# A change to a kernel

A Trainium2 kernel in raw Bass. Each change is traced through the code before it is run; then its result is given, and at the end why.

## The inputs

The reference program's inputs, by name, type and shape:

~~~text
x: float32 [2, 1024, 256]
ctx_1024: float32 [2, 77, 256]
mask_BxS2_bk0: bool [2, 77]
mask_Bx1xS2_if1: int32 [2, 1, 77]
L0_xattn_g1: float32 [256]
L0_xattn_b1: float32 [256]
L0_xattn_g2: float32 [256]
L0_xattn_b2: float32 [256]
L0_xattn_Wq: float32 [256, 1024]
L0_xattn_Wkv: float32 [256, 2048]
L0_xattn_Wout: float32 [1024, 256]
L0_ffn_gate_w: float32 [8, 256]
L0_ffn_expert_bias: float32 [8]
L0_ffn_w_up: float32 [8, 352, 256]
L0_ffn_w_down: float32 [8, 256, 352]
L0_ffn_shared_w_up: float32 [352, 256]
L0_ffn_shared_w_down: float32 [256, 352]
L1_xattn_Wq: float32 [256, 256]
L1_xattn_Wk: float32 [256, 256]
L1_xattn_Wv: float32 [256, 256]
L1_xattn_Wo: float32 [256, 256]
L1_ffn_w_gate: float32 [768, 256]
L1_ffn_w_up: float32 [768, 256]
L1_ffn_w_down: float32 [256, 768]
~~~

## The kernel

This version passes the check below. Parts that the changes do not touch are left out, as marked.

~~~python
from contextlib import ExitStack
import concourse.bass as bass
from concourse import mybir
ALU = mybir.AluOpType
ACT = mybir.ActivationFunctionType
AX = mybir.AxisListType
F32 = mybir.dt.float32
F32R = mybir.dt.float32r
BF16 = mybir.dt.bfloat16
I32 = mybir.dt.int32
U8 = mybir.dt.uint8
RMAX = bass.bass_isa.ReduceOp.max
ds = bass.ds
P = 128
B = 2
S = 1024
C = 77
CP = C + 1
D = 256
KT = D // P
NT = B * S // P
TB = 512
NTB = B * S // TB
EPS = 1e-5
MASKED = -1e30
# ... lines 26 to 37 stand in the diff
    with ExitStack() as stack:
        al = Alloc(nc, stack, "load")
        x_in = al.sem("x_in")
        ident_zero = al.sem("ident_zero")
        block = stack.enter_context(nc.Block())
        @block.sync
        def _(sp):
# ... lines 45 to 50 left out
        def _(pool):
# ... lines 52 to 55 left out
def norm_phase(nc, tag, x, ident, yt, yh, yl, twice=None):
    with ExitStack() as stack:
        al = Alloc(nc, stack, tag)
# ... lines 59 to 77 left out
        if twice:
# ... lines 79 to 82 left out
            ct = al.sb("ct", [P, KT, B, CP])
            pct = al.ps("pct", [P, KT, B, CP])
        block = stack.enter_context(nc.Block())
        rounds = 2 if twice else 1
        G = NT // 2
        if twice:
            @block.sync
            def _(sp):
# ... lines 91 to 94 left out
        def _(dve):
            nc.vector.memset(eps[:, :], EPS).then_inc(eps_set, 1)
            def moments(src, rows, n, first, count, done):
                with dve.Fori(0, count) as t:
                    nc.vector.bn_stats(stats[0:rows, ds(t + first, 1), :], src[0:rows, ds(t, 1), :]).then_inc(stats_done, 1)
# ... lines 100 to 104 left out
                nc.vector.reciprocal(r, r).then_inc(rstd_done, 1)
                dve.wait_ge(rstd_done, n)
            def normalise(dst, src, rows, first, count):
                with dve.Fori(0, count) as t:
                    nc.vector.tensor_scalar(dst[0:rows, ds(t, 1), :], src[0:rows, ds(t, 1), :],
                                            mv[0:rows, ds(t + first, 1), 0:1], rstd[0:rows, ds(t + first, 1)],
                                            ALU.subtract, ALU.mult).then_inc(y_done, 1)
            moments(x, P, 1, 0, NT, 0)
            normalise(y, x, P, 0, NT)
            if twice:
                dve.wait_ge(par_in, 32)
                moments(c_in, C, 2, NT, B, NT)
                normalise(cn, c_in, C, NT, B)
# ... lines 118 to 120 left out
                normalise(y, y, P, 0, NT)
            if yh is not None:
                with dve.Fori(0, G) as g:
# ... lines 124 to 127 left out
                    nc.vector.tensor_tensor(yl[:, :, ds(g * 2 * P, 2 * P)], part,
                                            f32(yh[:, :, :])[:, :, ds(g * 2 * P, 2 * P)], ALU.subtract)
# ... lines 130 to 135 left out
        def _(act):
# ... lines 137 to 151 left out
            with act.Fori(0, G // 4) as q:
                for i in range(4):
                    act.wait_ge(turned, q * 4 + i + 1)
                    for k in range(KT):
                        dst = yt[:, k:k + 1, ds((q * 4 + i) * 2 * P, 2 * P)]
# ... lines 157 to 159 left out
                        else:
                            nc.scalar.activation(dst, ptr[i][:, k:k + 1, :], ACT.Copy).then_inc(yt_done, 1)
        @block.tensor
        def _(pe):
# ... lines 164 to 180 left out
H0, DH = 16, 64
INNER = H0 * DH
NKT = S // P + 1
def value_phase(nc, wkv, yh, yl, ctx_h, ctx_l, v_dram):
    with ExitStack() as stack:
        al = Alloc(nc, stack, "val")
# ... lines 187 to 199 left out
        block = stack.enter_context(nc.Block())
        TILES = NT + B
        @block.sync
        def _(sp):
# ... lines 204 to 217 left out
        def _(dve):
# ... lines 219 to 221 left out
            nc.vector.tensor_tensor(wl[:, :, :], raw[:, :, :], f32(wh[:, :, :]), ALU.subtract).then_inc(w_split, 1)
# ... lines 223 to 232 left out
        def _(act):
            with act.Fori(0, NT // 2) as g:
                for i in range(2):
                    act.wait_ge(mm_done, g * 2)
                    col = (g * 2 + i) * P
                    nc.scalar.activation(zs[i][:, 0, :, :], f32(yh[:, :, :])[:, :, ds(col, P)], ACT.Copy)
                    nc.scalar.activation(zs[i][:, 1, :, :], f32(yl[:, :, :])[:, :, ds(col, P)], ACT.Copy).then_inc(z_ready, 1)
                for i in range(2):
                    act.wait_ge(mm_done, g * 2 + i + 1)
                    act.wait_ge(stored[i], g * 16)
                    nc.scalar.activation(vs[i][:, TB:2 * TB], pv[i][1][:, :], ACT.Copy).then_inc(v_act, 1)
            for b in range(B):
                act.wait_ge(mm_done, NT + b + 1)
                act.wait_ge(stored[b], NT // 2 * 16)
                nc.scalar.activation(vs[b][0:C, TB:2 * TB], pv[b][1][0:C, :], ACT.Copy).then_inc(v_act, 1)
        @block.tensor
        def _(pe):
            pe.wait_ge(w_split, 2)
            def tile(i, rows, high, low):
                for n in range(2):
                    cols = slice(n * TB, (n + 1) * TB)
                    parts = [(z, w, k) for k in range(KT) for z, w in ((high, wh), (high, wl), (low, wh))]
                    for m, (z, w, k) in enumerate(parts):
                        last = pe.matmul(pv[i][n][0:rows, :], z(k), w[:, k, cols],
# ... lines 257 to 263 left out
                    tile(i, P, lambda k: zs[i][:, 0, k, :], lambda k: zs[i][:, 1, k, :])
            pe.wait_ge(v_act, NT)
            pe.wait_ge(v_dve, NT)
            for b in range(B):
                tile(b, C, lambda k: ctx_h[:, k, b, 0:C], lambda k: ctx_l[:, k, b, 0:C])
# ... lines 269 to 291 stand in the diff
    JOBS = len(flat)
    first_job = [sum(len(s) for u in plan[:j] for s in u) for j in range(UNITS)]
# ... lines 294 to 302 stand in the diff
        wh = al.sb("wh", [P, KT, 2, P], F32R)
# ... lines 304 to 316 stand in the diff
        ones = al.sb("ones", [P, DH])
        onesr = al.sb("onesr", [P, P], F32R)
        mx = al.sb("mx", [P, 8, 3])
        negmax = al.sb("negmax", [P, 8])
        maxrow = al.sb("maxrow", [8, P], F32R)
        mrow_u = al.sb("mrow_u", [1, B, C], U8)
        mcol_u = al.sb("mcol_u", [P, B], U8)
        mrow = al.sb("mrow", [1, B, 4, CP], F32R)
# ... lines 325 to 327 left out
        side = [al.ps(f"side{i}", [P, TB]) for i in range(SIDE_BANKS)]
        par_in = al.sem("par_in")
        wo_in = al.sem("wo_in")
        mask_in = al.sem("mask_in")
        init_pool = al.sem("init_pool")
        init_dve = al.sem("init_dve")
        wh_done = al.sem("wh_done")
        wl_done = al.sem("wl_done")
# ... lines 336 to 341 stand in the diff
        exp_done = al.sem("exp_done")
# ... lines 343 to 348 stand in the diff
        HALF = slice(0, DH)
        LOWER = slice(DH, P)
        rows_of = (HALF, LOWER)
        @block.sync
        def _(sp):
            for s, w in ((0, wq), (1, wkv)):
                src = w[:, 0:INNER].rearrange("(k p) n -> p k n", p=P)
                sp.dma_start(wraw[:, :, s, 0:INNER], src).then_inc(par_in, 16)
                sp.dma_start(wraw[:, :, s, INNER:INNER + P], src[:, :, INNER - P:INNER]).then_inc(par_in, 16)
            sp.dma_start(mrow_u[:, :, :], mask.rearrange("(o b) s -> o b s", o=1)).then_inc(mask_in, 16)
            sp.dma_start(mcol_u[0:C, :], mask_cols).then_inc(mask_in, 16)
            def load_values(b, pair):
                rows = v_dram[b * (NKT - 1):(b + 1) * (NKT - 1), :, ds(pair * P, P)]
                sp.dma_start(v[b][:, 0:NKT - 1, :], rows.rearrange("t p n -> p t n")).then_inc(v_in[b], 16)
                sp.dma_start(v[b][0:C, NKT - 1, :], v_dram[NT + b, 0:C, ds(pair * P, P)]).then_inc(v_in[b], 16)
            def row_of_maxima(n, slot):
                sp.wait_ge(side_done, n + 1)
# ... lines 366 to 381 stand in the diff
            with sp.Fori(0, PAIRS - 1) as p:
# ... lines 383 to 388 stand in the diff
                for h in range(2):
                    nc.gpsimd.memset(f32(q2[s][h][:, :]), 0.0)
                    nc.gpsimd.memset(f32(k2[s][h][:, :]), 0.0)
            nc.gpsimd.memset(acc[1][:, :, :], 1.0)
            nc.gpsimd.memset(ones[:, :], 1.0)
            nc.gpsimd.memset(wo[:, 0, :], 0.0).then_inc(init_pool, 1)
            pool.sem_inc(acc_done, PSLOTS)
            with pool.Fori(0, PAIRS) as p:
# ... lines 397 to 403 stand in the diff
                        pool.wait_ge(exp_done, n + 1 + 2)
                        slot = probs[(j * NKT + t) % PSLOTS]
                        if t == 1:
                            nc.gpsimd.tensor_tensor(a[:, :, :], probs[(j * NKT) % PSLOTS][:, :, :], slot[:, :, :],
                                                    ALU.add).then_inc(acc_done, 2)
                        else:
                            pool.wait_ge(acc_done, n + PSLOTS)
                            nc.gpsimd.tensor_tensor(a[0:rows, :, :], a[0:rows, :, :], slot[0:rows, :, :],
                                                    ALU.add).then_inc(acc_done, 1)
# ... lines 413 to 452 stand in the diff
                        act.wait_ge(pv_done, g + 1)
                        act.wait_ge(acc_done, g + 1)
                        src = sc[(j * NKT + t) % 2][0:rows, :, :]
                        dst = probs[(j * NKT + t) % PSLOTS][0:rows, :, :]
                        if t < NKT - 1:
# ... lines 458 to 473 stand in the diff
            nc.vector.memset(f32(onesr[:, :]), 1.0)
            nc.vector.memset(f32(mrow[:, :, :, :]), MASKED)
            nc.vector.memset(o_raw[:, :], 0.0).then_inc(init_dve, 1)
            dve.wait_ge(mask_in, 32)
            dve.wait_ge(init_dve, 1)
            for i in range(4):
                nc.vector.tensor_scalar(mrow[:, :, i, 0:C], mrow_u[:, :, :], 1.0, -MASKED, ALU.subtract, ALU.mult)
            nc.vector.tensor_scalar(mcol[0:C, :], mcol_u[0:C, :], 1.0, -MASKED, ALU.subtract,
                                    ALU.mult).then_inc(init_dve, 1)
            dve.wait_ge(init_pool, 1)
            for s in range(2):
                for h in range(2):
                    last = nc.vector.memset(f32(k2[s][h][DH:DH + 1, :]), 1.0)
            last.then_inc(init_dve, 1)
            def weights(n, p):
                dve.wait_ge(wh_done, n)
                for s in range(2):
                    last = nc.vector.scalar_tensor_tensor(
# ... lines 492 to 498 stand in the diff
                    nc.vector.tensor_reduce(mx[:, i // 2, i % 2:i % 2 + 1], bank[:, :], AX.X,
                                            ALU.max).then_inc(side_done, 1)
                elif kind == "cmax":
                    nc.vector.tensor_reduce(mx[:, 4 * i:4 * i + 4, 2],
# ... lines 503 to 542 stand in the diff
                    u = p * UNITS + j
                    was = (j - 1) % UNITS
# ... lines 545 to 562 stand in the diff
            pe.wait_ge(init_pool, 1)
            pe.wait_ge(init_dve, 3)
            pe.wait_ge(wl_done, 1)
            PARTS = ((wh, yh, ctx_h), (wh, yl, ctx_l), (wl, yh, ctx_h))
            def job(kind, i, slot, unit, kslot, pslot, units):
                bank = side[slot]
                b = unit // 2
                if kind in "qk":
                    s = 0 if kind == "q" else 1
                    m = 0
                    w = CP if kind == "k" and i == 2 else TB
                    for k in range(KT):
                        for wt, lat, con in PARTS:
                            if w == CP:
                                rhs = con[:, k, b, :]
                            else:
                                at = b * S + (unit % 2 if kind == "q" else i) * TB
                                rhs = lat[:, k, at:at + TB]
                            last = pe.matmul(bank[:, 0:w], wt[:, k, s, :], rhs, start=(m == 0), stop=(m == 5))
                            m += 1
                elif kind == "max":
                    h, tile = i // 8, (i // 2) % 4
                    last = pe.matmul(bank[:, :], q1[unit % 2][h][:, tile * P:(tile + 1) * P],
                                     k1[kslot][h][:, (i % 2) * TB:(i % 2 + 1) * TB], start=True, stop=True)
                elif kind == "cmax":
                    pe.matmul(bank[:, 0:4 * CP], onesr[0:1, :], mrow[0:1, b, :, :].rearrange("o t c -> o (t c)"),
                              start=True, stop=True, skip_group_check=True)
                    for tile in range(4):
                        last = pe.matmul(bank[:, tile * CP:(tile + 1) * CP],
                                         q1[unit % 2][i][:, tile * P:(tile + 1) * P], k1[kslot][i][:, S:S + CP],
                                         start=False, stop=True, skip_group_check=True)
                elif kind == "turn":
                    pe.wait_ge(negmax_done, units)
                    last = pe.transpose(bank[0:8, 0:P], negmax[:, :], ident[:, :])
                elif kind == "sum":
                    pe.wait_ge(acc_done, units * NKT + PSLOTS)
# ... lines 599 to 605 stand in the diff
                                         wo[:, ds(pslot, 1), :], start=(tile == 0), stop=True, skip_group_check=True)
                return last
            def scores(j, t):
                rows = P if t < NKT - 1 else CP - 1
                dst = sc[(j * NKT + t) % 2]
                for h in range(2):
                    for m, (kk, qq) in enumerate(((k1, q1), (k2, q2))):
                        last = pe.matmul(dst[0:rows, h, :], kk[j // 2][h][:, t * P:t * P + rows], qq[j % 2][h][:, :],
                                         start=(m == 0), stop=(m == 1))
                last.then_inc(sc_ready, 1)
            def values(j, t):
                rows = P if t < NKT - 1 else C
                pr = probs[(j * NKT + t) % PSLOTS]
                for h in range(2):
                    last = pe.matmul(po[rows_of[h], :], v[j // 2][0:rows, t, rows_of[h]], pr[0:rows, h, :],
                                     start=(t == 0), stop=(t == NKT - 1), skip_group_check=True)
                last.then_inc(pv_done, 1)
            for n, (kind, i) in enumerate(prologue):
# ... lines 624 to 630 stand in the diff
            with pe.Fori(0, PAIRS) as p:
                n = 0
                for j in range(UNITS):
                    u = p * UNITS + j
                    def scores_of(t):
                        g = u * NKT + t
                        pe.wait_ge(exp_done, g + 1)
                        scores(j, t)
                    pe.wait_ge(row_in, u * 32 + 32)
                    scores_of(0)
                    for t in range(NKT):
# ... lines 642 to 648 stand in the diff
                                unit = i
                                if j == 2:
                                    pe.wait_ge(wl_done, p + 2)
                            elif kind == "k":
                                unit = 2 * ((j // 2 + 1) % 2)
# ... lines 654 to 660 stand in the diff
                                pslot, units = (j - 1) % 2, u
                            elif kind == "out":
                                pslot, units = (p if j == 0 else p + 1), u
                            job(kind, i, n % SIDE_BANKS, unit, kslot, pslot, units).then_inc(side_ready, 1)
# ... lines 665 to 676 stand in the diff
E = 8
HID = 352
HT = (HID + P - 1) // P
HR = [min(P, HID - i * P) for i in range(HT)]
LOW_ROW = 32
def experts_phase(nc, gate_w, bias, w_up, w_down, s_up, s_down, rank_c, pick_c, yt, yh, yl, x, ident):
    with ExitStack() as stack:
        al = Alloc(nc, stack, "moe")
# ... lines 685 to 738 left out
        block = stack.enter_context(nc.Block())
        @block.sync
        def _(sp):
            for dst, src in ((gate_raw[:, :, :], gate_w.rearrange("(k p) e -> p k e", p=P)),
                             (bias_row[:, :], bias.rearrange("(o e) -> o e", o=1)),
                             (rank[:, :], rank_c), (pick_raw[:, :, :], pick_c)):
                sp.dma_start(dst, src).then_inc(gate_in, 16)
# ... lines 746 to 754 left out
        def _(pool):
# ... lines 756 to 761 left out
        def _(act):
            for i in range(NTB):
                act.wait_ge(logit_ready, i + 1)
                nc.scalar.activation(logits[:, i * TB:(i + 1) * TB], pg[i][0:E, :], ACT.Copy).then_inc(logit_done, 1)
# ... lines 766 to 768 left out
            for k in range(KT):
                nc.scalar.activation(up[:, k, :, :], up_raw[:, k, :, :], ACT.Copy).then_inc(cast_up, 1)
            for i in range(NTB):
                act.wait_ge(wturned, i + 1)
                nc.scalar.activation(wrow[0:E, i * TB:(i + 1) * TB], pg[i][0:E, :], ACT.Copy).then_inc(w_high, 1)
            with act.Fori(0, NTB) as tb:
                for pos in range(E + 1):
                    e = pos - 1
                    for i in range(HT):
# ... lines 778 to 780 left out
                        dst = s_hidden if pos == 0 else hidden[e % 2]
                        nc.scalar.activation(dst[0:HR[i], i, :], pup[i][0:HR[i], :], ACT.Relu).then_inc(relu_done, 1)
        @block.vector
        def _(dve):
            steps = 0
            def link(instruction):
# ... lines 787 to 789 left out
                dve.wait_ge(chain, steps)
# ... lines 791 to 793 left out
            nc.vector.tensor_tensor(gate_l[:, :, :], gate_raw[:, :, :], f32(gate_h[:, :, :]),
                                    ALU.subtract).then_inc(gate_split, 1)
            dve.wait_ge(sh_in, 16 * (HT + 1))
            link(nc.vector.tensor_copy(sup_h[:, :, :], sup_raw[:, :, :]))
            nc.vector.tensor_tensor(sup_l[:, :, :], sup_raw[:, :, :], f32(sup_h[:, :, :]),
                                    ALU.subtract).then_inc(sh_split, 1)
# ... lines 800 to 819 left out
            nc.vector.tensor_tensor(weight[:, :, :], weight[:, :, :], score[:, :, :], ALU.mult).then_inc(chosen, 1)
            for i in range(NTB):
                dve.wait_ge(w_high, i + 1)
                cols = slice(i * TB, (i + 1) * TB)
                nc.vector.tensor_tensor(wrow[LOW_ROW:LOW_ROW + E, cols], pg[i][0:E, :], f32(wrow[0:E, cols]),
                                        ALU.subtract).then_inc(w_low, 1)
            def weigh(tb, e):
                dve.wait_ge(bc_ready, tb * E + (e + 1))
                dve.wait_ge(up_ready, tb * ((E + 1) * HT) + e * HT)
                nc.vector.tensor_tensor(routed[e % 2][:, :, :], yt[:, :, ds(tb * TB, TB)],
                                        pw[e % 2][:, :].unsqueeze(1).to_broadcast([P, KT, TB]),
                                        ALU.mult).then_inc(in_ready, 1)
            def square(tb, pos):
# ... lines 833 to 835 left out
                nc.vector.tensor_tensor(t[0:HR[2], 2, :], t[0:HR[2], 2, :], t[0:HR[2], 2, :],
                                        ALU.mult).then_inc(sq_done, 1)
            with dve.Fori(0, NTB) as tb:
# ... lines 839 to 844 left out
                for i in range(2):
                    dst = x[:, ds(tb * 4 + 2 * i, 2), :].rearrange("p t d -> p (t d)")
# ... lines 847 to 849 left out
        def _(pe):
# ... lines 851 to 875 left out
            def upward(tb, pos):
                if pos:
                    pe.wait_ge(in_ready, tb * E + pos)
                for i in range(HT):
                    cols = slice(i * P, i * P + HR[i])
# ... lines 881 to 918 left out
def narrow_attention_phase(nc, ctx_dram, mask, wq, wk, wv, wo, head_c, vw_dram, yh, yl, x, ident):
    with ExitStack() as stack:
        al = Alloc(nc, stack, "nar")
# ... lines 922 to 960 left out
        norm_done = al.sem("norm_done")
# ... lines 962 to 969 left out
        def _(sp):
# ... lines 971 to 984 left out
        def _(pool):
            with pool.Fori(0, B) as b:
                for i in range(TILES):
# ... lines 988 to 990 left out
                    nc.gpsimd.tensor_tensor(p[:, :, :], p[:, :, :],
                                            tot[i % 2][:, :].unsqueeze(2).to_broadcast([P, H1, C]),
                                            ALU.mult).then_inc(norm_done, 1)
        @block.scalar
        def _(act):
            act.wait_ge(ct_turned, 1)
            nc.scalar.activation(ct[:, :, :, :], ps[:, 0, 0:KT * B * C].rearrange("p (k b c) -> p k b c", k=KT, b=B),
                                 ACT.Copy).then_inc(ct_done, 1)
            for i in range(4):
                dst = (kt, vt)[i // 2]
                act.wait_ge(kv_ready, i + 1)
                nc.scalar.activation(dst[:, i % 2, :, :], ps[:, i, 0:B * C].rearrange("p (b c) -> p b c", b=B),
                                     ACT.Copy).then_inc(kv_done, 1)
            for n in range(B * H1):
                act.wait_ge(vw_ready, n + 1)
                nc.scalar.activation(vw[0:C, n // H1, n % H1, :], ptr[0:C, n % 3, 0:2, :].rearrange("p a b -> p (a b)"),
                                     ACT.Copy).then_inc(vw_done, 1)
            with act.Fori(0, B) as b:
# ... lines 1009 to 1012 left out
                def turn(i):
# ... lines 1014 to 1018 left out
                    nc.scalar.activation(prt[i % 2][0:LAST_C, NC - 1, :], ptr[0:LAST_C, 2, NC - 9, :],
                                         ACT.Copy).then_inc(prt_done, 1)
# ... lines 1021 to 1027 left out
        def _(dve):
            steps = 0
            def link(instruction):
# ... lines 1031 to 1033 left out
                dve.wait_ge(prep, steps)
# ... lines 1035 to 1050 left out
            with dve.Fori(0, B) as b:
                def finish(i):
                    n = b * TILES + i
                    dve.wait_ge(exp_done, n + 1)
                    dve.wait_ge(norm_done, b * TILES + max(i - 1, 0))
                    nc.vector.tensor_reduce(tot[i % 2][:, :], pr[i % 2][:, :, :], AX.X, ALU.add).then_inc(tot_done, 1)
                    dve.wait_ge(tot_done, n + 1)
                    nc.vector.reciprocal(tot[i % 2][:, :], tot[i % 2][:, :]).then_inc(inv_done, 1)
                def add(i):
                    n = b * TILES + i
                    dve.wait_ge(o_ready, n + 1)
                    dst = x[:, ds(n, 1), :].rearrange("p o d -> p (o d)")
                    nc.vector.tensor_tensor(dst, po[:, 0:D], dst, ALU.add).then_inc(x_done, 1)
                for i in range(TILES + LAG):
                    if i < TILES:
# ... lines 1066 to 1072 left out
                        nc.vector.tensor_tensor(
                            pr[i % 2][:, :, :].rearrange("p (g h) c -> p g h c", g=4), s,
                            top[i % 2][:, :].rearrange("p (g h) -> p g h", g=4).unsqueeze(3).to_broadcast([P, 4, HG, C]),
                            ALU.subtract).then_inc(sub_done, 1)
# ... lines 1077 to 1080 left out
        def _(pe):
# ... lines 1082 to 1106 left out
            with pe.Fori(0, B) as b:
# ... lines 1108 to 1124 left out
                def turn(i):
                    pe.wait_ge(norm_done, b * TILES + (i + 1))
                    pe.wait_ge(prt_done, b * TILES + i)
                    flat = pr[i % 2][:, :, :].rearrange("p h c -> p (h c)")
# ... lines 1129 to 1156 left out
def quantised_ffn_phase(nc, w_gate, w_up, w_down, yt, xh, xl, x, ident, out):
    with ExitStack() as stack:
        al = Alloc(nc, stack, "ffn")
# ... lines 1160 to 1204 left out
        def _(sp):
# ... lines 1206 to 1209 left out
            for b in range(B):
                dst = out[b].rearrange("(h t p) d -> h p t d", p=P, h=2)
                for h in range(2):
                    n = 2 * b + h
                    sp.wait_ge(y_done, 2 * (n + 1))
                    sp.dma_start(dst[h], x[:, 4 * n:4 * n + 4, :]).then_inc(stored, 16)
            sp.wait_ge(stored, 64)
        @block.gpsimd
        def _(pool):
# ... lines 1219 to 1222 left out
        def _(act):
            done = 0
            for n, (dst, count) in enumerate(((wt_h[0], 3), (wt_h[1], 3), (wd, 3))):
                for i in range(count):
                    done += 1
                    act.wait_ge(w_turned, done)
                    src = pm[(done - 1) % 8]
# ... lines 1230 to 1264 left out
            for n in range(NTB):
                cols = slice(n * TB, (n + 1) * TB)
# ... lines 1267 to 1269 left out
        def _(dve):
            steps = 0
            def link(instruction):
# ... lines 1273 to 1275 left out
                dve.wait_ge(chain, steps)
            def make_scale(n, times=None):
# ... lines 1278 to 1283 left out
                if times is None:
                    nc.vector.reciprocal(r, s).then_inc(scaled, 1)
                else:
                    link(nc.vector.reciprocal(r, s))
                    nc.vector.tensor_scalar(r, r, other, factor, ALU.mult, ALU.mult).then_inc(scaled, 1)
# ... lines 1289 to 1294 left out
            for n in range(3):
# ... lines 1296 to 1307 left out
                nc.vector.tensor_tensor(t, t, s.unsqueeze(2).to_broadcast([P, NB, BLOCK]), ALU.mult).then_inc(w_quant, 1)
# ... lines 1309 to 1313 left out
            nc.vector.tensor_tensor(xl[:, :, :], yt[:, :, :], f32(xh[:, :, :]), ALU.subtract).then_inc(x_quant, 1)
            for n in range(2):
                for i in range(3):
                    dve.wait_ge(w_high, 3 * n + i + 1)
                    src = pm[(3 * n + i) % 8]
                    for k in range(KT):
                        cols = slice(i * 2 * P, (i + 1) * 2 * P)
# ... lines 1321 to 1327 left out
            for t in range(FT):
                dve.wait_ge(g_round, t + 1)
                nc.vector.tensor_scalar(gate[:, t, :], gate[:, t, :], ROUND, None, ALU.subtract).then_inc(g_int, 1)
# ... lines 1331 to 1337 left out
            for t in range(FT):
# ... lines 1339 to 1342 left out
                nc.vector.tensor_tensor(gate[:, t, :], gate[:, t, :], sg, ALU.mult).then_inc(p_done, 1)
# ... lines 1344 to 1347 left out
            for t in range(FT):
                dve.wait_ge(p_round, t + 1)
                nc.vector.scalar_tensor_tensor(out=gate[:, t, :], in0=gate[:, t, :], scalar=ROUND, in1=upv[:, t, :],
                                               op0=ALU.subtract, op1=ALU.mult).then_inc(o_done, 1)
# ... lines 1352 to 1356 left out
            for n in range(NTB):
                cols = slice(n * TB, (n + 1) * TB)
                dve.wait_ge(o_round, n + 1)
                nc.vector.tensor_scalar(gate[:, :, cols], gate[:, :, cols], ROUND, None, ALU.subtract).then_inc(o_int, 1)
                for i in range(2):
                    dve.wait_ge(y_ready, 2 * n + i + 1)
                    dst = x[:, 4 * n + 2 * i:4 * n + 2 * i + 2, :].rearrange("p t d -> p (t d)")
                    nc.vector.scalar_tensor_tensor(out=dst, in0=pm[(2 * n + i) % 4][:, :], scalar=scale[:, O:O + 1],
                                                   in1=dst, op0=ALU.mult, op1=ALU.add).then_inc(y_done, 1)
        @block.tensor
        def _(pe):
            done = 0
            for n in range(3):
                pe.wait_ge(w_quant, n + 1)
                for i in range(3):
                    bank = pm[done % 8]
                    if done >= 8:
                        pe.wait_ge(w_low, 1)
                    for a in range(2):
                        for b in range(2):
                            if n < 2:
                                src, at = tmp[n][:, 2 * i + b, a * P:(a + 1) * P], (a * 2 + b) * P
                            else:
                                flat = tmp[2].rearrange("p t d -> p (t d)").rearrange("p (t f) -> p t f", t=KT)
                                f = 2 * i + a
                                src, at = flat[:, b, f * P:(f + 1) * P], (a * 2 + b) * P
# ... lines 1383 to 1402 left out
            for n in range(NTB):
                pe.wait_ge(o_int, n + 1)
                for i in range(2):
                    if 2 * n + i >= 4:
                        pe.wait_ge(y_done, 2 * n + i - 3)
                    bank = pm[(2 * n + i) % 4]
# ... lines 1409 to 1415 left out
def cross_attention_and_experts_twice(nc, a, out):
    v_dram = nc.dram_tensor("v_scratch", (NT + B, P, INNER), F32, kind="Internal").ap()
    vw_dram = nc.dram_tensor("vw_scratch", (B, HC, D), F32, kind="Internal").ap()
    with ExitStack() as stack:
        al = Alloc(nc, stack, "res")
# ... lines 1421 to 1425 left out
        with ExitStack() as first:
# ... lines 1427 to 1429 left out
            with nc.sbuf_tensor("yt0", [P, KT, B * S], F32) as yt:
# ... lines 1431 to 1434 left out
        yt = stack.enter_context(nc.sbuf_tensor("yt", [P, KT, B * S], F32))
# ... lines 1436 to 1481 left out
~~~

## The check

Each version is built for the chip and then run in the instruction-level simulator with its race detector on. The run must end, and the outputs must be finite and agree with the reference within bounds. A version can fail by a data race, a semaphore race, a deadlock, NaN or inf, wrong values, a read of memory that it has not written, or a refusal by the build. The simulator fills memory that was never written with NaN and refuses most reads of bytes that still belong to an earlier tile.

## Change 1, to the kernel above

~~~diff
--- before.py
+++ after.py
@@ -26,12 +26,19 @@
 class Alloc:
     def __init__(self, nc, stack, tag):
         self.nc, self.stack, self.tag = nc, stack, tag
+        self.sems = []
+        stack.callback(self.clear)
+    def clear(self):
+        if self.sems:
+            self.nc.clear_and_free_semaphores(self.sems)
+            self.nc.all_engine_barrier()
     def sb(self, name, shape, dt=F32):
         return self.stack.enter_context(self.nc.sbuf_tensor(f"{self.tag}_{name}", shape, dt))
     def ps(self, name, shape, dt=F32):
         return self.stack.enter_context(self.nc.psum_tensor(f"{self.tag}_{name}", shape, dt))
     def sem(self, name):
-        return self.stack.enter_context(self.nc.semaphore(f"{self.tag}_{name}"))
+        self.sems.append(self.nc.alloc_semaphore(f"{self.tag}_{name}"))
+        return self.sems[-1]
 def f32(ap):
     return ap.bitcast(F32)
 def load_phase(nc, x_dram, x, ident):
@@ -269,23 +276,17 @@
 UNITS = 4
 PAIRS = H0 // 2
 PSLOTS = 6
+NORM_STEP = 4
 SIDE_BANKS = 3
 def side_jobs(j):
-    steps = [[] for _ in range(NKT)]
     m = [("max", i) for i in range(16)]
-    steps[1] += m[0:3]
-    steps[2] += m[3:5] + [("sum", 0)]
-    steps[3] += m[5:9]
-    steps[4] += [("out", 0)] + m[9:12]
-    steps[5] += [("out", 1)] + m[12:16]
-    steps[6] += [("cmax", 0), ("cmax", 1)]
-    steps[7] += [("turn", 0)]
-    steps[8] += [("q", (j + 2) % UNITS)]
-    if j % 2 == 0:
-        steps[0] += [("k", 0)]
-        steps[2] += [("k", 1)]
-        steps[4] += [("k", 2)]
-    return steps
+    sum_, out, turn, q = [("sum", 0)], [("out", 0), ("out", 1)], [("turn", 0)], [("q", (j + 2) % UNITS)]
+    context = [("cmax", 0), ("cmax", 1)]
+    if j % 2:
+        return [m[0:2], m[2:5], m[5:6] + sum_, m[6:8], m[8:10], m[10:13], m[13:16] + context, turn + q, out]
+    k = [("k", i) for i in range(3)]
+    return [m[0:2], m[2:4] + k[0:1], m[4:6] + sum_, m[6:7] + k[1:2], m[7:10], m[10:13] + k[2:3],
+            m[13:16] + context, turn + q, out]
 def attention_phase(nc, wq, wkv, wout, mask, mask_cols, yh, yl, ctx_h, ctx_l, v_dram, x, ident):
     plan = [side_jobs(j) for j in range(UNITS)]
     flat = [job for unit in plan for step in unit for job in step]
@@ -294,9 +295,20 @@
     prologue = ([("k", 0), ("k", 1), ("k", 2), ("q", 0), ("q", 1)] + [("max", i) for i in range(16)]
                 + [("cmax", 0), ("cmax", 1), ("turn", 0)])
     PRO = len(prologue)
-    def before(n):
+    on_dve = [sum(kind != "sum" for kind, _ in flat[:n]) for n in range(JOBS + 1)]
+    DVE_JOBS = on_dve[JOBS]
+    sums = [n for n, (kind, _) in enumerate(flat) if kind == "sum"]
+    SPLITS = sum(kind in "qk" for kind, _ in flat)
+    PRO_SPLITS = sum(kind in "qk" for kind, _ in prologue)
+    splits = [("q" if kind == "q" else "k") for kind, _ in prologue + flat if kind in "qk"]
+    MOVES = {"q": 4, "k": 6}
+    def moved_before(p, h):
+        former = splits[(PRO_SPLITS + h) % 2:PRO_SPLITS + h:2]
+        of_a_pair = splits[PRO_SPLITS + h % 2::2]
+        return 16 * (p * sum(MOVES[kind] for kind in of_a_pair) + sum(MOVES[kind] for kind in former))
+    def user_before(n):
         back = next(m for m in range(1, JOBS) if ((n - m) % JOBS) % SIDE_BANKS == n % SIDE_BANKS)
-        return back
+        return (n - back) % JOBS, int(n - back < 0)
     with ExitStack() as stack:
         al = Alloc(nc, stack, "att")
         wraw = al.sb("wraw", [P, KT, 2, INNER + P])
@@ -304,13 +316,14 @@
         wl = al.sb("wl", [P, KT, 2, P], F32R)
         wo = al.sb("wo", [P, PAIRS + 1, D])
         KW = S + CP
-        q1 = [[al.sb(f"q1{s}{h}", [P, TB], F32R) for h in range(2)] for s in range(2)]
-        q2 = [[al.sb(f"q2{s}{h}", [P, TB], F32R) for h in range(2)] for s in range(2)]
+        q12 = [[al.sb(f"q{s}{h}", [P, 2, TB], F32R) for h in range(2)] for s in range(2)]
+        q1, q2 = ([[t[:, n, :] for t in slot] for slot in q12] for n in range(2))
         k1 = [[al.sb(f"k1{s}{h}", [P, KW], F32R) for h in range(2)] for s in range(2)]
         k2 = [[al.sb(f"k2{s}{h}", [P, KW], F32R) for h in range(2)] for s in range(2)]
         v = [al.sb(f"v{b}", [P, NKT, P]) for b in range(B)]
         probs = [al.sb(f"probs{i}", [P, 2, TB]) for i in range(PSLOTS)]
         acc = [al.sb(f"acc{i}", [P, 2, TB]) for i in range(2)]
+        stage = [al.sb(f"stage{i}", [P, 2, TB], F32R) for i in range(2)]
         o_raw = al.sb("o_raw", [P, TB])
         o_inv = al.sb("o_inv", [P, TB])
         o_norm = al.sb("o_norm", [P, TB])
@@ -336,6 +349,7 @@
         side_ready = al.sem("side_ready")
         side_done = al.sem("side_done")
         high_done = al.sem("high_done")
+        moved = [al.sem(f"moved{i}") for i in range(2)]
         negmax_done = al.sem("negmax_done")
         row_in = al.sem("row_in")
         sc_ready = al.sem("sc_ready")
@@ -343,6 +357,7 @@
         pv_done = al.sem("pv_done")
         acc_done = al.sem("acc_done")
         o_copied = al.sem("o_copied")
+        sum_done = al.sem("sum_done")
         norm_done = al.sem("norm_done")
         v_in = [al.sem(f"v_in{b}") for b in range(B)]
         block = stack.enter_context(nc.Block())
@@ -366,16 +381,42 @@
                 for h in range(2):
                     sp.dma_start(f32(q2[slot][h][DH:DH + 1, :]).rearrange("o (t p) -> o t p", p=P),
                                  f32(maxrow[4 * h:4 * h + 4, :])).then_inc(row_in, 16)
+            def move(kind, i, highs, n, slot, kslot):
+                w = CP if (kind, i) == ("k", 2) else TB
+                cols = slice(i * TB, i * TB + w)
+                sp.wait_ge(high_done, highs)
+                for h in range(2):
+                    src = f32(stage[slot][rows_of[h], 0, 0:w])
+                    if kind == "q":
+                        sp.dma_start(f32(q12[i % 2][h][HALF, :, :]),
+                                     src.unsqueeze(1).to_broadcast([DH, 2, TB])).then_inc(moved[slot], 16)
+                    else:
+                        for half in (HALF, LOWER):
+                            sp.dma_start(f32(k1[kslot][h][half, cols]), src).then_inc(moved[slot], 16)
+                sp.wait_ge(side_done, n)
+                for h in range(2):
+                    src = f32(stage[slot][rows_of[h], 1, 0:w])
+                    dst = q1[i % 2][h][LOWER, :] if kind == "q" else k2[kslot][h][HALF, cols]
+                    sp.dma_start(f32(dst), src).then_inc(moved[slot], 16)
             load_values(0, 0)
             load_values(1, 0)
             sp.dma_start(wo[:, 1:PAIRS + 1, :], wout.rearrange("(n p) d -> p n d", p=P)).then_inc(wo_in, 16)
             sp.wait_ge(init_pool, 1)
-            sp.wait_ge(init_dve, 1)
+            sp.wait_ge(init_dve, 3)
+            for n in range(PRO_SPLITS):
+                move(*prologue[n], n + 1, n + 1, n % 2, 0)
             row_of_maxima(PRO - 1, 0)
             def pair(p, last):
+                n = h = 0
                 for j in range(UNITS):
-                    turn = first_job[j] + sum(len(s) for s in plan[j][:7])
-                    row_of_maxima(p * JOBS + (PRO + turn), (j + 1) % 2)
+                    for kind, i in sum(plan[j], []):
+                        if kind in "qk":
+                            move(kind, i, p * SPLITS + (PRO_SPLITS + h + 1), p * DVE_JOBS + (PRO + on_dve[n + 1]),
+                                 (PRO_SPLITS + h) % 2, (j // 2 + 1) % 2)
+                            h += 1
+                        elif kind == "turn":
+                            row_of_maxima(p * DVE_JOBS + (PRO + on_dve[n]), (j + 1) % 2)
+                        n += 1
                     if j % 2 and not last:
                         sp.wait_ge(pv_done, (p * UNITS + j + 1) * NKT + PSLOTS)
                         load_values(j // 2, p + 1)
@@ -383,6 +424,8 @@
                 pair(p, False)
             pair(PAIRS - 1, True)
             sp.wait_ge(row_in, (PAIRS * UNITS + 1) * 32)
+            for i in range(2):
+                sp.wait_ge(moved[(PRO_SPLITS + i) % 2], moved_before(PAIRS, i))
         @block.gpsimd
         def _(pool):
             for s in range(2):
@@ -397,7 +440,7 @@
                 for j in range(UNITS):
                     u = p * UNITS + j
                     a = acc[j % 2]
-                    pool.wait_ge(norm_done, u)
+                    pool.wait_ge(norm_done, u + 1)
                     for t in range(1, NKT):
                         rows = P if t < NKT - 1 else C
                         n = u * NKT + t
@@ -413,40 +456,31 @@
         @block.scalar
         def _(act):
             act.sem_inc(exp_done, 2)
+            act.sem_inc(o_copied, 1)
             act.wait_ge(par_in, 16 * 4)
             def weights(p):
                 for s in range(2):
                     last = nc.scalar.activation(wh[:, :, s, :], wraw[:, :, s, ds(p * P, P)], ACT.Copy,
                                                 scale=0.125 if s == 0 else 1.0)
                 last.then_inc(wh_done, 1)
-            def high(job, n, highs, slot):
-                kind, i = job
+            def high(kind, i, n, bank, slot, moves):
                 act.wait_ge(side_ready, n + 1)
-                bank = side[slot]
-                for h in range(2):
-                    if kind == "q":
-                        nc.scalar.activation(q1[i % 2][h][HALF, :], bank[rows_of[h], :], ACT.Copy)
-                        last = nc.scalar.activation(q2[i % 2][h][HALF, :], bank[rows_of[h], :], ACT.Copy)
-                    else:
-                        i, kslot = i
-                        w = CP if i == 2 else TB
-                        for half in (HALF, LOWER):
-                            last = nc.scalar.activation(k1[kslot][h][half, i * TB:i * TB + w],
-                                                        bank[rows_of[h], 0:w], ACT.Copy)
-                        i = (i, kslot)
-                last.then_inc(high_done, 1)
+                if moves is not None:
+                    act.wait_ge(moved[slot], moves)
+                w = CP if (kind, i) == ("k", 2) else TB
+                nc.scalar.activation(stage[slot][:, 0, 0:w], side[bank][:, 0:w], ACT.Copy).then_inc(high_done, 1)
             weights(0)
-            highs = 0
             act.wait_ge(init_pool, 1)
             act.wait_ge(init_dve, 3)
             for n, job in enumerate(prologue):
                 if job[0] in "qk":
-                    high(("k", (job[1], 0)) if job[0] == "k" else job, n, highs, n % SIDE_BANKS)
+                    high(*job, n, n % SIDE_BANKS, n % 2, moved_before(0, n - PRO_SPLITS) if n >= 2 else None)
             with act.Fori(0, PAIRS) as p:
+                splits = 0
                 for j in range(UNITS):
                     u = p * UNITS + j
                     n = first_job[j]
-                    for t in range(NKT):
+                    def exponentials(t):
                         g = u * NKT + t
                         rows = P if t < NKT - 1 else C
                         act.wait_ge(sc_ready, g + 1)
@@ -458,16 +492,21 @@
                             nc.scalar.activation(dst, src, ACT.Exp).then_inc(exp_done, 1)
                         else:
                             nc.scalar.activation(dst, src, ACT.Exp, bias=mcol[0:C, j // 2:j // 2 + 1]).then_inc(exp_done, 1)
+                    exponentials(0)
+                    for t in range(NKT):
+                        if t + 1 < NKT:
+                            exponentials(t + 1)
                         if j == 2 and t == 0:
-                            act.wait_ge(side_done, p * JOBS + (PRO + first_job[2]))
+                            act.wait_ge(side_done, p * DVE_JOBS + (PRO + on_dve[first_job[2]]))
                             weights(p + 1)
                         for kind, i in plan[j][t]:
                             if kind in "qk":
-                                job = ("k", (i, (j // 2 + 1) % 2)) if kind == "k" else (kind, i)
-                                high(job, p * JOBS + (PRO + n), None, n % SIDE_BANKS)
+                                high(kind, i, p * JOBS + (PRO + n), n % SIDE_BANKS, (PRO_SPLITS + splits) % 2,
+                                     moved_before(p, splits))
+                                splits += 1
                             n += 1
-                    act.wait_ge(pv_done, (u + 1) * NKT + PSLOTS)
-                    act.wait_ge(norm_done, u + 1)
+                    act.wait_ge(pv_done, u * NKT + (NKT + PSLOTS))
+                    act.wait_ge(norm_done, u + (1 + 1))
                     nc.scalar.activation(o_raw[:, :], po[:, :], ACT.Copy).then_inc(o_copied, 1)
         @block.vector
         def _(dve):
@@ -492,7 +531,7 @@
                         out=wl[:, :, s, :], in0=wraw[:, :, s, ds(p * P, P)], scalar=0.125 if s == 0 else 1.0,
                         in1=f32(wh[:, :, s, :]), op0=ALU.mult, op1=ALU.subtract)
                 last.then_inc(wl_done, 1)
-            def job(kind, i, n, slot, highs, units, kslot):
+            def job(kind, i, n, d, slot, highs, highs_slot, units):
                 bank = side[slot]
                 dve.wait_ge(side_ready, n + 1)
                 if kind == "max":
@@ -503,40 +542,35 @@
                                             bank[:, 0:4 * CP].rearrange("p (t c) -> p t c", c=CP), AX.X,
                                             ALU.max).then_inc(side_done, 1)
                     if i == 1:
-                        dve.wait_ge(side_done, n + 1)
+                        dve.wait_ge(side_done, d + 1)
                         nc.vector.tensor_reduce(negmax[:, :], mx[:, :, :], AX.X, ALU.max,
                                                 negate=True).then_inc(negmax_done, 1)
                 elif kind == "turn":
                     dve.wait_ge(row_in, units * 32)
                     nc.vector.tensor_copy(maxrow[:, :], bank[0:8, 0:P]).then_inc(side_done, 1)
-                elif kind == "sum":
-                    nc.vector.reciprocal(o_inv[:, :], bank[:, :]).then_inc(side_done, 1)
-                    dve.wait_ge(side_done, n + 1)
-                    dve.wait_ge(o_copied, units)
-                    nc.vector.tensor_tensor(o_norm[:, :], o_raw[:, :], o_inv[:, :], ALU.mult).then_inc(norm_done, 1)
                 elif kind == "out":
                     tile = i
                     dst = x[:, tile:tile + 2, :].rearrange("p t d -> p (t d)")
                     nc.vector.tensor_tensor(dst, bank[:, :], dst, ALU.add).then_inc(side_done, 1)
                 else:
                     dve.wait_ge(high_done, highs + 1)
-                    for h in range(2):
-                        if kind == "q":
-                            hi = q1[i % 2][h][HALF, :]
-                            last = nc.vector.tensor_tensor(q1[i % 2][h][LOWER, :], bank[rows_of[h], :], f32(hi),
-                                                           ALU.subtract)
-                        else:
-                            w = CP if i == 2 else TB
-                            hi = k1[kslot][h][HALF, i * TB:i * TB + w]
-                            last = nc.vector.tensor_tensor(k2[kslot][h][HALF, i * TB:i * TB + w],
-                                                           bank[rows_of[h], 0:w], f32(hi), ALU.subtract)
+                    w = CP if (kind, i) == ("k", 2) else TB
+                    st = stage[highs_slot]
+                    last = nc.vector.tensor_tensor(st[:, 1, 0:w], bank[:, 0:w], f32(st[:, 0, 0:w]), ALU.subtract)
                     last.then_inc(side_done, 1)
+            def inverse(slot, quarter):
+                cols = slice(quarter * P, (quarter + 1) * P)
+                return nc.vector.reciprocal(o_inv[:, cols], side[slot][:, cols])
+            def normalise(units):
+                dve.wait_ge(sum_done, units + 1)
+                dve.wait_ge(o_copied, units + 1)
+                nc.vector.tensor_tensor(o_norm[:, :], o_raw[:, :], o_inv[:, :], ALU.mult).then_inc(norm_done, 1)
             weights(1, 0)
+            dve.sem_inc(norm_done, 1)
             highs = 0
             for n, (kind, i) in enumerate(prologue):
-                job(kind, i, n, n % SIDE_BANKS, highs, 0, 0)
+                job(kind, i, n, n, n % SIDE_BANKS, highs, highs % 2, 0)
                 highs += kind in "qk"
-            per_pair = sum(kind in "qk" for kind, _ in flat)
             with dve.Fori(0, PAIRS) as p:
                 n = h = 0
                 for j in range(UNITS):
@@ -545,18 +579,31 @@
                     for t in range(NKT):
                         if j == 2 and t == 0:
                             weights(p + 2, p + 1)
+                        if t == NORM_STEP:
+                            normalise(u)
                         for kind, i in plan[j][t]:
                             if kind == "out":
                                 i = was * (TB // P) + 2 * i
-                            units = u + 1 if kind == "turn" else u
-                            job(kind, i, p * JOBS + (PRO + n), n % SIDE_BANKS, p * per_pair + (highs + h), units,
-                                (j // 2 + 1) % 2)
+                            if kind == "sum":
+                                dve.wait_ge(side_ready, p * JOBS + (PRO + n + 1))
+                                inverse(n % SIDE_BANKS, 0)
+                                inverse(n % SIDE_BANKS, 1)
+                            else:
+                                job(kind, i, p * JOBS + (PRO + n), p * DVE_JOBS + (PRO + on_dve[n]), n % SIDE_BANKS,
+                                    p * SPLITS + (highs + h), (highs + h) % 2, u + 1)
+                            if n - 1 in sums:
+                                inverse((n - 1) % SIDE_BANKS, 2)
+                                inverse((n - 1) % SIDE_BANKS, 3).then_inc(sum_done, 1)
                             h += kind in "qk"
                             n += 1
             end = PAIRS * JOBS + PRO
-            job("sum", 0, end, 0, None, PAIRS * UNITS, None)
+            dve.wait_ge(side_ready, end + 1)
+            for quarter in range(4):
+                last = inverse(0, quarter)
+            last.then_inc(sum_done, 1)
+            normalise(PAIRS * UNITS)
             for i in range(2):
-                job("out", (UNITS - 1) * (TB // P) + 2 * i, end + 1 + i, 1 + i, None, None, None)
+                job("out", (UNITS - 1) * (TB // P) + 2 * i, end + 1 + i, None, 1 + i, None, None, None)
         @block.tensor
         def _(pe):
             pe.sem_inc(pv_done, PSLOTS)
@@ -599,7 +646,7 @@
                     for h in range(2):
                         last = pe.matmul(bank[rows_of[h], :], ones[:, :], acc[pslot][:, h, :], start=True, stop=True)
                 elif kind == "out":
-                    pe.wait_ge(norm_done, units + 1)
+                    pe.wait_ge(norm_done, units + (1 + 1))
                     for tile in range(2):
                         last = pe.matmul(bank[:, tile * D:(tile + 1) * D],
                                          o_norm[:, (2 * i + tile) * P:(2 * i + tile + 1) * P],
@@ -624,7 +671,8 @@
                 if n >= SIDE_BANKS:
                     pe.wait_ge(side_done, n - SIDE_BANKS + 1)
                 if kind == "max" and i == 0:
-                    pe.wait_ge(side_done, 5)
+                    for ahead in range(2):
+                        pe.wait_ge(moved[(PRO_SPLITS + ahead) % 2], moved_before(0, ahead))
                 job(kind, i, n % SIDE_BANKS, i if kind == "q" else 0, 0, None, 1).then_inc(side_ready, 1)
             pe.wait_ge(side_done, PRO)
             pe.wait_ge(wo_in, 16)
@@ -642,7 +690,11 @@
                         if t + 1 < NKT:
                             scores_of(t + 1)
                         for kind, i in plan[j][t]:
-                            pe.wait_ge(side_done, p * JOBS + (PRO + n - before(n) + 1))
+                            last, pairs_ago = user_before(n)
+                            if flat[last][0] == "sum":
+                                pe.wait_ge(sum_done, p * UNITS + (sum(f < last for f in sums) + 1 - UNITS * pairs_ago))
+                            else:
+                                pe.wait_ge(side_done, p * DVE_JOBS + (PRO + on_dve[last + 1] - DVE_JOBS * pairs_ago))
                             nxt = (j + 1) % UNITS
                             unit, kslot, pslot, units = nxt, nxt // 2, None, None
                             if kind == "q":
@@ -654,7 +706,9 @@
                                 if j == 2:
                                     pe.wait_ge(wl_done, p + 2)
                             elif kind == "max" and i == 0:
-                                pe.wait_ge(side_done, p * JOBS + (PRO + n))
+                                splits = sum(k in "qk" for k, _ in flat[:n])
+                                for ahead in range(2):
+                                    pe.wait_ge(moved[(PRO_SPLITS + splits + ahead) % 2], moved_before(p, splits + ahead))
                             elif kind == "turn":
                                 units = u + 2
                             elif kind == "sum":
@@ -665,12 +719,12 @@
                             n += 1
                         pe.wait_ge(exp_done, u * NKT + (t + 1 + 2))
                         if t == 0:
-                            pe.wait_ge(o_copied, u)
+                            pe.wait_ge(o_copied, u + 1)
                             if j % 2 == 0:
                                 pe.wait_ge(v_in[j // 2], p * 32 + 32)
                         values(j, t)
             end = PAIRS * JOBS + PRO
-            pe.wait_ge(side_done, end)
+            pe.wait_ge(side_done, PAIRS * DVE_JOBS + PRO)
             job("sum", 0, 0, 0, None, (UNITS - 1) % 2, PAIRS * UNITS).then_inc(side_ready, 1)
             for i in range(2):
                 job("out", i, 1 + i, 0, None, PAIRS, PAIRS * UNITS).then_inc(side_ready, 1)
~~~

### Trace

1. The hunks in order.
 - `Alloc`: semaphores come from `alloc_semaphore`; a stack callback clears and frees them, then runs a barrier.
 - `side_jobs`: new job order. `out` moves to step 8, `turn` and `q` to step 7, `k` to steps 1, 3 and 5 of even units.
 - Tables: `on_dve`, `sums`, `splits`, `moved_before`, `user_before`.
 - SBUF: `q12` replaces `q1`/`q2`; two `stage` tiles.
 - Semaphores: `moved[2]`, `sum_done`.
 - SP: `move` carries q and k halves by DMA; `init_dve` wait 3.
 - Pool: `norm_done` offset by 1.
 - ACT: one copy per split into `stage`, exp one step ahead, `o_copied` offset by 1.
 - DVE: one subtract per split, reciprocal in quarters, `normalise` at step 4.
 - PE: waits rewritten.

2. `Alloc`. `stack.callback(self.clear)` is registered before any tensor or Block, so it runs last, after the Block has closed. A barrier follows the clear, so a later phase cannot start early. What Block exit does is not printed.

3. Plan sizes. Odd units: 2+3+2+2+2+3+5+2+2 = 23. Even units: 2+3+3+2+3+4+5+2+2 = 26. JOBS = 98, DVE_JOBS = 94, PRO = 24. 98 is not a multiple of 3; does the bank wrap correctly? `user_before(0)` gives job 96 (96%3=0), `user_before(1)` gives 97 (slot 1), `user_before(2)` gives 95 (slot 2), and from 3 on it goes back 3. At p=0, n=0 the wait is 24+93-94 = 23, already met after the wait for PRO. Jobs 95 to 97 are `q`, `out`, `out`, so no `sum_done` wait crosses a pair.

4. `side_done` without sums. DVE increments it once per non-sum job. `cmax` waits `d+1` with d = p*94+24+on_dve[n]; SP waits on_dve[n]+1 for `turn` and on_dve[n+1] for a split, the same number. `side_ready` still counts every job, and DVE waits p*98+24+n+1 for a sum.

5. The quartered reciprocal. In an even unit the sum ends step 2; the next job, `max` 6, is followed by quarters 2 and 3, then `sum_done`. Could the bank be overwritten between? The third job after the sum waits `sum_done` of p*4+(sums before)+1, which follows all quarters. DVE reaches it after only job sum+1, which PE issues without that wait. `normalise(u)` at step 4 waits `sum_done` u+1, which step 3 has given. The Trainium skill ("VectorE: DVE Perf Modes") warns that same-engine read-after-write needs a semaphore; this wait supplies it.

6. `norm_done` and `o_copied`. Both start at 1. In unit u, `normalise(u)` needs `o_copied` u+1 (unit u-1 copied) and makes `norm_done` u+2. ACT's copy at the end of unit u waits u+2, so the old `o_raw` was read. PE's `out` waits u+2. `o_norm` is rewritten after DVE handled the `out` jobs of unit u-1, which waited `side_ready`. At u=0, `o_raw` is zero, `acc[1]` is 1.0 and `wo` slot 0 is zero, so nothing is added. Pool in unit u waits u+1, hence the sum in unit u-1, reading `acc[j%2]`, is over. At the end: 1+32+1 = 34 meets `units + (1 + 1)` with units 32; `sum_done` 33 and `o_copied` 33 also match.

7. `moved` counts. A q split issues 2+2 = 4 DMAs, a k split 4+2 = 6, as in `MOVES`. PRO_SPLITS = 5 and SPLITS = 10, so slot parity is kept from pair to pair. For prologue n=2, h=-3 gives `splits[0:2:2]` = [k], 96: right for slot 0. For n=3, `splits[1:3:2]` gives 96 for slot 1. The first `max` waits slot 1 for k,q = 160 and slot 0 for k,k,q = 256, covering all five. Inside the loop h and h+1 cover both parities; of_a_pair starts at 5+h%2, the same parity. Can later DMAs fill the count while earlier ones are in flight? The "DMA: Bandwidth & Descriptors" page of the Trainium skill warns of this. Here a new DMA on a slot needs `high_done`, and ACT increments that only after waiting for all former increments of the slot, so each threshold is the greatest reachable total.

8. `stage` hazards. ACT rewrites half 0 after `moved[slot]`. DVE writes half 1 after `high_done`, so transitively after the old moves. DVE also reads the PSUM bank only after ACT has finished with it. Width 78 is used alike by ACT, DVE and SP for ("k", 2), so no unwritten column is read. The subtract has one PSUM input and one SBUF input.

9. Destinations. For q, both planes of `q12[...][HALF]` get the high part; `q1` LOWER gets the low. For k, both halves of `k1` get the high part and `k2` HALF the low. Row DH is left to the maxima and to the 1.0 row. `q2` rows above DH stay zero from Pool's memset; SP waits `init_pool` 1 and `init_dve` 3 before any move. Source and destination are both viewed as fp32, so no cast arises on the SP queue. The broadcast repeats only the source.

10. Is q overwritten while in use? The q job at step 7 of unit j targets `q12[j%2]`, which unit j's scores read. PE issues `scores_of(8)` before the step-7 jobs, and the skill's TensorE page says matmuls complete in program order, so `side_ready` of the q job implies those reads are finished. ACT, then SP, follow that. The k job in unit 0 targets slot 1, whose last readers were unit 3's scores and earlier `max` jobs; unit 2 targets slot 0, last read by unit 1. Both are earlier on PE.

11. Is new data there in time? Unit 1's `max` 0 waits for unit 0's k and q; unit 2's scores come later. Unit 3's `max` 0 covers pair p+1's k slot 0 and q0, and the next unit 0's covers q1. `row_in` goes to u*32+32 per unit; DVE's `turn` waits (u+1)*32 before rewriting `maxrow`.

12. Cycles. ACT runs exp(t+1) before splits of step t; PE issues scores(t+1) before those jobs. The exp needs `acc_done` g+1: exp 6 of unit u needs 9u+7, and Pool's first add gives 9u+8 after `norm_done` u+1, set in unit u-1. The ACT wait at j=2 covers only jobs before unit 2, whose `out` jobs need `norm_done` from step 4. DVE's `weights(p+2, p+1)` waits on ACT, which needs only scores(1) of unit 2. PE waits `wl_done` p+2 for both k and q of unit 2. SP's order of k, `turn`, q matches PE's; its `pv_done` wait comes after the q move is issued. No cycle appears.

13. Space. `stage` adds 8,192 bytes per partition. The attention tiles total 143,780 bytes; x, yh, yl, the context tiles and ident add about 52,160, giving about 195,940 against about 212,800. If `yt0` were also alive, about 212,324 would still fit before padding. Its lifetime lies in left-out lines, but the attention call takes no `yt`.

14. Closure names. ACT's and PE's local `splits` do not touch the list read by `moved_before`, which is bound in the outer function. Argument counts of `job`, `high` and `move` agree at each call.

15. Weighing. No fault was found. The riskiest access is SP's q move into `q12[j%2]` in the unit that still uses that slot; it closes through `scores_of(t + 1)` ahead of the job, then `side_ready`, `high_done` and `sp.wait_ge(high_done, highs)`. Residual risk lies in unseen builder behaviour around freeing semaphores. The forecast is a pass.

Verdict before the run: it passes the check (chance of passing: 87 in 100).

### Result

The version passed the check.

## Why change 1 passed

A near version failed with a semaphore race:

~~~text
SemaphoreRace: Activation (I-309) waits for semaphore $100 n1_eps_set >= 1 but is not ordered after Pool (I-76) (cleared it to 0), which can make it false again: on hardware the wait may pass before that, after it, or never.
~~~

From that version to this one:

~~~diff
--- before.py
+++ after.py
@@ -28,5 +28,9 @@
         self.nc, self.stack, self.tag = nc, stack, tag
         self.sems = []
-        stack.callback(lambda: self.sems and nc.clear_and_free_semaphores(self.sems))
+        stack.callback(self.clear)
+    def clear(self):
+        if self.sems:
+            self.nc.clear_and_free_semaphores(self.sems)
+            self.nc.all_engine_barrier()
     def sb(self, name, shape, dt=F32):
         return self.stack.enter_context(self.nc.sbuf_tensor(f"{self.tag}_{name}", shape, dt))
~~~

Each phase now takes its semaphores with `alloc_semaphore` and, when its stack unwinds, calls `clear_and_free_semaphores(self.sems)`. The place most easily broken is the gap between that clear and the next phase.

The near version made only this call in its callback. Its message shows Pool (I-76) clearing semaphore $100 to 0, and Activation (I-309) waiting for the same semaphore under the next owner's name, `n1_eps_set >= 1`, with nothing ordering the wait after the clear. Likely the clear belongs to the phase before, whose freed number was handed out again; the message does not name that phase.

The Trainium skill's overview states that each engine has its own instruction stream and that the engines synchronise only through semaphores. A later place in the program therefore does not put Activation's wait after Pool's clear. DVE's `memset(eps[:, :], EPS).then_inc(eps_set, 1)` could also come before the clear and be wiped out, leaving the wait unmet; that outcome was not run.

In this version `self.nc.all_engine_barrier()` follows the clear inside `clear`, so no engine enters the next phase before Pool has cleared. The two versions differ in nothing else, so the barrier is what removes the race. The rule that the next phase's wait must be ordered after the clear before it comes from the message.

On a chip. No chip run of this version is shown, and a pass in the simulator leaves that open.

The trace in hindsight. The forecast was right. Step 2 decided it: it names the barrier after the clear and what that barrier prevents. Step 15 puts the greatest risk in the q move instead, though the near failure lay in `Alloc`.

Step 1 is false in "`turn` and `q` to step 7": the old plan already had `steps[7] += [("turn", 0)]`; only `q` moved, from step 8. Step 12 is false in "needs only scores(1) of unit 2": ACT's `weights(p + 1)` also waits for `side_done` of p*94 + 71 and follows unit 1's `pv_done` and `norm_done` waits. No cycle results.

Step 13 rests partly on left-out allocations, and step 2 leaves Block exit open. The pass settles the doubt about freeing semaphores for the simulator, and the space doubt for the build.

To carry over. When a change clears and frees semaphores at the end of a phase so that the next phase can reuse their numbers, check that something orders every engine's first wait and increment in the next phase after the clear.
